# Reordering of the deformable-sampling pipeline across the tensor, scalar and vector engines, with an earlier far-offset flag and retuned warm-up matmuls

A Trainium2 kernel in raw Bass, reviewed for correctness before it was run.

## The reference

~~~python
import numpy as np
import jax
import jax.numpy as jnp
def _softmax(x, axis=-1):
    return jax.nn.softmax(x, axis=axis)
def _gelu(x):
    return jax.nn.gelu(x, approximate=True)
def _silu(x):
    return jax.nn.silu(x)
def _sigmoid(x):
    return jax.nn.sigmoid(x)
def _layernorm(x, axis=-1, eps=1e-05):
    m = jnp.mean(x, axis=axis, keepdims=True)
    v = jnp.var(x, axis=axis, keepdims=True)
    return (x - m) / jnp.sqrt(v + eps)
def _scatter_add(tgt, idx, src, axis=0):
    return tgt.at[idx].add(src)
def _segment_sum(src, seg, n):
    return jax.ops.segment_sum(src, seg, n)
kernel_name = 'mk_conv_attn_hybrid_d2_conv_nhwc128_r4_65f8a1'
def setup_inputs(seed: int=0):
    np.random.seed(seed)
    _w = jnp.asarray
    def _rec_inputs():
        import jax
        import jax.numpy as jnp
        _gk = jax.random.key(seed)
        x = -0.0002928 + 1 * jax.random.normal(jax.random.fold_in(_gk, 1), (8, 16, 16, 32), jnp.float32)
        return x
    x = _rec_inputs()
    def _L0_conv_setup():
        import jax, jax.numpy as jnp
        import numpy as np
        N, H, W, C, G, K = (8, 16, 16, 32, 8, 3)
        GC = C // G
        P = K * K
        PAD = DIL = STRIDE = 1
        OS = 1.0
        EPS = 1e-06
        H_IN, W_IN = (H + 2 * PAD, W + 2 * PAD)
        def _grid_sample_nhwc(img, grid):
            B, Hi, Wi, Cc = img.shape
            gx = (grid[..., 0] + 1.0) * (Wi * 0.5) - 0.5
            gy = (grid[..., 1] + 1.0) * (Hi * 0.5) - 0.5
            x0 = jnp.floor(gx)
            y0 = jnp.floor(gy)
            wx1 = gx - x0
            wy1 = gy - y0
            b = jnp.arange(B).reshape(B, 1, 1)
            def tap(xi, yi, wgt):
                valid = (xi >= 0) & (xi <= Wi - 1) & (yi >= 0) & (yi <= Hi - 1)
                xc = jnp.clip(xi, 0, Wi - 1).astype(jnp.int32)
                yc = jnp.clip(yi, 0, Hi - 1).astype(jnp.int32)
                return img[b, yc, xc] * (wgt * valid)[..., None]
            return tap(x0, y0, (1 - wx1) * (1 - wy1)) + tap(x0 + 1, y0, wx1 * (1 - wy1)) + tap(x0, y0 + 1, (1 - wx1) * wy1) + tap(x0 + 1, y0 + 1, wx1 * wy1)
        def _forward(x, w_in, b_in, dw_w, dw_b, ln_g, ln_b, w_off, b_off, w_msk, b_msk, w_out, b_out):
            n = x.shape[0]
            x_proj = x @ w_in + b_in
            x1 = jax.lax.conv_general_dilated(x, dw_w, (1, 1), [((K - 1) // 2,) * 2] * 2, dimension_numbers=('NHWC', 'HWIO', 'NHWC'), feature_group_count=C) + dw_b
            mu = jnp.mean(x1, -1, keepdims=True)
            var = jnp.mean((x1 - mu) ** 2, -1, keepdims=True)
            x1 = (x1 - mu) * jax.lax.rsqrt(var + EPS) * ln_g + ln_b
            x1 = jax.nn.gelu(x1, approximate=False)
            offset = x1 @ w_off + b_off
            mask = jax.nn.softmax((x1 @ w_msk + b_msk).reshape(n, H, W, G, P), axis=-1)
            ry = (DIL * (K - 1) // 2 + 0.5 + jnp.arange(H, dtype=jnp.float32) * STRIDE) / H_IN
            rx = (DIL * (K - 1) // 2 + 0.5 + jnp.arange(W, dtype=jnp.float32) * STRIDE) / W_IN
            ref = jnp.stack([jnp.broadcast_to(rx[None, :], (H, W)), jnp.broadcast_to(ry[:, None], (H, W))], -1)
            ks = jnp.arange(K, dtype=jnp.float32) * DIL - DIL * (K - 1) // 2
            gxk, gyk = jnp.meshgrid(ks, ks, indexing='ij')
            pts = jnp.stack([gxk / W_IN, gyk / H_IN], -1).reshape(P, 2)
            pts = jnp.tile(pts, (G, 1))
            loc = (ref[:, :, None, :] + pts[None, None, :, :] * OS).reshape(1, H, W, G * P * 2)
            snorm = jnp.tile(jnp.array([W_IN, H_IN], jnp.float32), G * P)
            loc = loc + offset * OS / snorm
            grids = (2.0 * loc - 1.0).reshape(n, H * W, G, P, 2)
            grids = grids.transpose(0, 2, 1, 3, 4).reshape(n * G, H * W, P, 2)
            x_pad = jnp.pad(x_proj, ((0, 0), (PAD, PAD), (PAD, PAD), (0, 0)))
            img = x_pad.reshape(n, H_IN, W_IN, G, GC).transpose(0, 3, 1, 2, 4).reshape(n * G, H_IN, W_IN, GC)
            sampled = _grid_sample_nhwc(img, grids)
            m = mask.reshape(n, H * W, G, P).transpose(0, 2, 1, 3).reshape(n * G, H * W, P)
            out = (sampled * m[..., None]).sum(2)
            out = out.reshape(n, G, H * W, GC).transpose(0, 2, 1, 3).reshape(n, H, W, C)
            return out @ w_out + b_out
        key = jax.random.key(seed)
        k = jax.random.split(key, 8)
        s = 0.02
        f = jnp.float32
        return {'x': jax.random.normal(k[0], (N, H, W, C), f), 'w_in': jax.random.normal(k[1], (C, C), f) * (1.0 / np.sqrt(C)), 'b_in': jnp.zeros((C,), f), 'dw_w': jax.random.normal(k[2], (K, K, 1, C), f) * s, 'dw_b': jnp.zeros((C,), f), 'ln_g': jnp.ones((C,), f), 'ln_b': jnp.zeros((C,), f), 'w_off': jax.random.normal(k[3], (C, G * P * 2), f) * s, 'b_off': jax.random.normal(k[4], (G * P * 2,), f) * s, 'w_msk': jax.random.normal(k[5], (C, G * P), f) * s, 'b_msk': jnp.zeros((G * P,), f), 'w_out': jax.random.normal(k[6], (C, C), f) * (1.0 / np.sqrt(C)), 'b_out': jnp.zeros((C,), f)}
    _L0_conv_all = _L0_conv_setup()
    _L0_conv_in = {k: v for k, v in _L0_conv_all.items() if k in ('w_in', 'b_in', 'dw_w', 'dw_b', 'ln_g', 'ln_b', 'w_off', 'b_off', 'w_msk', 'b_msk', 'w_out', 'b_out')}
    del _L0_conv_all
    def _L1_attn_setup():
        import jax, jax.numpy as jnp
        import numpy as np
        key = jax.random.key(seed)
        x = jax.random.normal(key, (4, 1024, 32), dtype=jnp.float32)
        return {'x': x}
    _L1_attn_all = _L1_attn_setup()
    _L1_attn_in = {k: v for k, v in _L1_attn_all.items() if k in ()}
    del _L1_attn_all
    def _L1_ffn_setup():
        import jax, jax.numpy as jnp
        import numpy as np
        B, N, D, C, E, K = (8, 2048, 32, 32, 8, 2)
        key = jax.random.key(seed)
        k0, k1, k2 = jax.random.split(key, 3)
        x = jax.random.normal(k0, (B, N, D), dtype=jnp.float32)
        router_w = jax.random.normal(k1, (D, E), dtype=jnp.float32) * 0.05
        router_b = jnp.zeros((E,), dtype=jnp.float32)
        expert_w = jax.random.normal(k2, (E, D, C), dtype=jnp.float32) * (1.0 / np.sqrt(D))
        expert_b = jnp.zeros((E, C), dtype=jnp.float32)
        return {'x': x, 'router_w': router_w, 'router_b': router_b, 'expert_w': expert_w, 'expert_b': expert_b}
    _L1_ffn_all = _L1_ffn_setup()
    _L1_ffn_in = {k: v for k, v in _L1_ffn_all.items() if k in ('router_w', 'router_b', 'expert_w', 'expert_b')}
    del _L1_ffn_all
    return {'x': x, 'L0_conv_w_in': _L0_conv_in['w_in'], 'L0_conv_b_in': _L0_conv_in['b_in'], 'L0_conv_dw_w': _L0_conv_in['dw_w'], 'L0_conv_dw_b': _L0_conv_in['dw_b'], 'L0_conv_ln_g': _L0_conv_in['ln_g'], 'L0_conv_ln_b': _L0_conv_in['ln_b'], 'L0_conv_w_off': _L0_conv_in['w_off'], 'L0_conv_b_off': _L0_conv_in['b_off'], 'L0_conv_w_msk': _L0_conv_in['w_msk'], 'L0_conv_b_msk': _L0_conv_in['b_msk'], 'L0_conv_w_out': _L0_conv_in['w_out'], 'L0_conv_b_out': _L0_conv_in['b_out'], 'L1_ffn_router_w': _L1_ffn_in['router_w'], 'L1_ffn_router_b': _L1_ffn_in['router_b'], 'L1_ffn_expert_w': _L1_ffn_in['expert_w'], 'L1_ffn_expert_b': _L1_ffn_in['expert_b']}
def reference(x, L0_conv_w_in, L0_conv_b_in, L0_conv_dw_w, L0_conv_dw_b, L0_conv_ln_g, L0_conv_ln_b, L0_conv_w_off, L0_conv_b_off, L0_conv_w_msk, L0_conv_b_msk, L0_conv_w_out, L0_conv_b_out, L1_ffn_router_w, L1_ffn_router_b, L1_ffn_expert_w, L1_ffn_expert_b):
    import jax
    import jax.numpy as jnp
    def _L0_conv_ref(x, w_in, b_in, dw_w, dw_b, ln_g, ln_b, w_off, b_off, w_msk, b_msk, w_out, b_out):
        import jax, jax.numpy as jnp
        import numpy as np
        N, H, W, C, G, K = (8, 16, 16, 32, 8, 3)
        GC = C // G
        P = K * K
        PAD = DIL = STRIDE = 1
        OS = 1.0
        EPS = 1e-06
        H_IN, W_IN = (H + 2 * PAD, W + 2 * PAD)
        def _grid_sample_nhwc(img, grid):
            B, Hi, Wi, Cc = img.shape
            gx = (grid[..., 0] + 1.0) * (Wi * 0.5) - 0.5
            gy = (grid[..., 1] + 1.0) * (Hi * 0.5) - 0.5
            x0 = jnp.floor(gx)
            y0 = jnp.floor(gy)
            wx1 = gx - x0
            wy1 = gy - y0
            b = jnp.arange(B).reshape(B, 1, 1)
            def tap(xi, yi, wgt):
                valid = (xi >= 0) & (xi <= Wi - 1) & (yi >= 0) & (yi <= Hi - 1)
                xc = jnp.clip(xi, 0, Wi - 1).astype(jnp.int32)
                yc = jnp.clip(yi, 0, Hi - 1).astype(jnp.int32)
                return img[b, yc, xc] * (wgt * valid)[..., None]
            return tap(x0, y0, (1 - wx1) * (1 - wy1)) + tap(x0 + 1, y0, wx1 * (1 - wy1)) + tap(x0, y0 + 1, (1 - wx1) * wy1) + tap(x0 + 1, y0 + 1, wx1 * wy1)
        def _forward(x, w_in, b_in, dw_w, dw_b, ln_g, ln_b, w_off, b_off, w_msk, b_msk, w_out, b_out):
            n = x.shape[0]
            x_proj = x @ w_in + b_in
            x1 = jax.lax.conv_general_dilated(x, dw_w, (1, 1), [((K - 1) // 2,) * 2] * 2, dimension_numbers=('NHWC', 'HWIO', 'NHWC'), feature_group_count=C) + dw_b
            mu = jnp.mean(x1, -1, keepdims=True)
            var = jnp.mean((x1 - mu) ** 2, -1, keepdims=True)
            x1 = (x1 - mu) * jax.lax.rsqrt(var + EPS) * ln_g + ln_b
            x1 = jax.nn.gelu(x1, approximate=False)
            offset = x1 @ w_off + b_off
            mask = jax.nn.softmax((x1 @ w_msk + b_msk).reshape(n, H, W, G, P), axis=-1)
            ry = (DIL * (K - 1) // 2 + 0.5 + jnp.arange(H, dtype=jnp.float32) * STRIDE) / H_IN
            rx = (DIL * (K - 1) // 2 + 0.5 + jnp.arange(W, dtype=jnp.float32) * STRIDE) / W_IN
            ref = jnp.stack([jnp.broadcast_to(rx[None, :], (H, W)), jnp.broadcast_to(ry[:, None], (H, W))], -1)
            ks = jnp.arange(K, dtype=jnp.float32) * DIL - DIL * (K - 1) // 2
            gxk, gyk = jnp.meshgrid(ks, ks, indexing='ij')
            pts = jnp.stack([gxk / W_IN, gyk / H_IN], -1).reshape(P, 2)
            pts = jnp.tile(pts, (G, 1))
            loc = (ref[:, :, None, :] + pts[None, None, :, :] * OS).reshape(1, H, W, G * P * 2)
            snorm = jnp.tile(jnp.array([W_IN, H_IN], jnp.float32), G * P)
            loc = loc + offset * OS / snorm
            grids = (2.0 * loc - 1.0).reshape(n, H * W, G, P, 2)
            grids = grids.transpose(0, 2, 1, 3, 4).reshape(n * G, H * W, P, 2)
            x_pad = jnp.pad(x_proj, ((0, 0), (PAD, PAD), (PAD, PAD), (0, 0)))
            img = x_pad.reshape(n, H_IN, W_IN, G, GC).transpose(0, 3, 1, 2, 4).reshape(n * G, H_IN, W_IN, GC)
            sampled = _grid_sample_nhwc(img, grids)
            m = mask.reshape(n, H * W, G, P).transpose(0, 2, 1, 3).reshape(n * G, H * W, P)
            out = (sampled * m[..., None]).sum(2)
            out = out.reshape(n, G, H * W, GC).transpose(0, 2, 1, 3).reshape(n, H, W, C)
            return out @ w_out + b_out
        return _forward(x, w_in, b_in, dw_w, dw_b, ln_g, ln_b, w_off, b_off, w_msk, b_msk, w_out, b_out)
    def _L1_attn_ref(x):
        import jax, jax.numpy as jnp
        import numpy as np
        scores = jnp.einsum('bsd,btd->bst', x, x)
        attn_weights = jax.nn.softmax(scores, axis=-1)
        return jnp.einsum('bst,btd->bsd', attn_weights, x)
    def _L1_ffn_ref(x, router_w, router_b, expert_w, expert_b):
        import jax, jax.numpy as jnp
        import numpy as np
        B, N, D, C, E, K = (8, 2048, 32, 32, 8, 2)
        router_probs = jax.nn.softmax(x @ router_w + router_b, axis=-1)
        top_p, top_i = jax.lax.top_k(router_probs, K)
        top_p = top_p / jnp.sum(top_p, axis=-1, keepdims=True)
        expert_out = jnp.einsum('bnd,edc->bnec', x, expert_w) + expert_b
        gathered = jnp.take_along_axis(expert_out, top_i[..., None], axis=2)
        return jnp.einsum('bnk,bnkc->bnc', top_p, gathered)
    def _gn(v, G=32, eps=1e-05):
        B_, H_, W_, C_ = v.shape
        g = v.reshape(B_, H_, W_, G, C_ // G)
        m = jnp.mean(g, axis=(1, 2, 4), keepdims=True)
        s = jnp.var(g, axis=(1, 2, 4), keepdims=True)
        return ((g - m) / jnp.sqrt(s + eps)).reshape(v.shape)
    def _ln_c(v, eps=1e-06):
        m = jnp.mean(v, axis=-1, keepdims=True)
        s = jnp.var(v, axis=-1, keepdims=True)
        return (v - m) / jnp.sqrt(s + eps)
    def _ln_t(v, eps=1e-05):
        m = jnp.mean(v, axis=-1, keepdims=True)
        s = jnp.var(v, axis=-1, keepdims=True)
        return (v - m) / jnp.sqrt(s + eps)
    def _to_tokens(v):
        B_, H_, W_, C_ = v.shape
        return v.reshape(B_, H_ * W_, C_)
    def _from_tokens(t, like):
        return t.reshape(like.shape)
    x = x + _L0_conv_ref(_gn(x), L0_conv_w_in, L0_conv_b_in, L0_conv_dw_w, L0_conv_dw_b, L0_conv_ln_g, L0_conv_ln_b, L0_conv_w_off, L0_conv_b_off, L0_conv_w_msk, L0_conv_b_msk, L0_conv_w_out, L0_conv_b_out)
    t = _to_tokens(x)
    t = t + _L1_attn_ref(_ln_t(t))
    t = t + _L1_ffn_ref(_ln_t(t), L1_ffn_router_w, L1_ffn_router_b, L1_ffn_expert_w, L1_ffn_expert_b)
    x = _from_tokens(t, x)
    return x
_drawn_inputs = setup_inputs
def setup_inputs(seed=0):
    import zlib
    import numpy as np
    out = dict(_drawn_inputs(seed))
    spreads = {'L0_conv_b_in': (0.0, 0.1),
     'L0_conv_dw_b': (0.0, 0.1),
     'L0_conv_ln_g': (1.0, 0.2),
     'L0_conv_ln_b': (0.0, 0.36),
     'L0_conv_b_msk': (0.0, 0.1),
     'L0_conv_b_out': (0.0, 0.1),
     'L1_ffn_router_b': (0.0, 0.1),
     'L1_ffn_expert_b': (0.0, 0.1)}
    factors = {}
    for name, (base, spread) in spreads.items():
        noise = np.random.default_rng([zlib.crc32(name.encode()), seed]).standard_normal(out[name].shape)
        drawn = base * np.exp(spread * noise) if base else spread * noise
        out[name] = jnp.asarray(drawn.astype(out[name].dtype))
    for name, factor in factors.items():
        out[name] = (out[name] * factor).astype(out[name].dtype)
    return out
~~~

## The kernel before

This version passed the check below.

Parts that the change does not touch are left out, as marked.

~~~python
from contextlib import ExitStack
import concourse.bass as bass
from concourse import mybir
F32 = mybir.dt.float32
I32 = mybir.dt.int32
ALU = mybir.AluOpType
ACT = mybir.ActivationFunctionType
AX = mybir.AxisListType.X
NI, H, W, C = 8, 16, 16, 32
P = NI * H
G, GC = 8, 4
K = 3
NP = K * K
NOFF, NMSK = 2 * NP * G, NP * G
NPROJ = NOFF + NMSK
PAD = 2 * NI
D = K
TW = 2 * K - 1
NX = 4
CHUNKS = tuple((x0, NX) for x0 in range(0, W, NX))
NCH = len(CHUNKS)
NJ = W * G
SLOTS = 3
PADY = K - 1
HP = H + 2 * PADY
VECTOR_PAIRS = ((0, 0), (0, 1), (1, 0), (0, 2), (1, 1), (1, 2))
POOL_PAIRS = ((2, 0), (2, 1), (2, 2))
PAIRS_OF_ROW = tuple(tuple((ky, ty - ky) for ky in range(K) if 0 <= ty - ky < D) for ty in range(TW))
PIECES = (((0, 2), (2, 5)), ((0, 5),), ((0, 5),), ((0, 5),), ((0, 2), (2, 4), (4, 5)))
HALVES = 2
GA = 2
GI = NI // GA
GT = GI * HALVES
NT = NI * HALVES
NE = 8
GN_EPS, CONV_EPS, LN_EPS = 1e-5, 1e-6, 1e-5
SCORE_BOUND = float(C)
LOG_EXP = "natural_log_exp_and_others"
OUT_OF_RACE = -1e30
WARM = {"start": 3, "group sums": 3, "squares": 2, "normalised": 1, "layer norm": 0,
        "projection weights": 1, "token norm": 12, "lnT": 2, "second norm": 3,
        "second norm, last group": 6, "ln2T": 2}
def bcast(ap, dim, n):
    shape = list(ap.shape)
    return ap.unsqueeze(dim).to_broadcast(shape[:dim] + [n] + shape[dim:])
def hybrid_block(nc, a, out):
    with ExitStack() as ctx:
        def sb(name, shape, dt=F32):
            return ctx.enter_context(nc.sbuf_tensor(name, shape, dt))
        def sem(name):
            return ctx.enter_context(nc.semaphore(name))
        x_rows = sb("x_rows", [P, W * C])
        x_tok = sb("x_tok", [P, GA, GI, HALVES, C])
        vec_rows = sb("vec_rows", [NP + 1, 4, C])
        ln_rows = sb("ln_rows", [2, 4, C])
        w_in4 = sb("w_in4", [P, C])
        w_out4 = sb("w_out4", [P, C])
# ... lines 58 to 60 left out
        expert_b8 = sb("expert_b8", [GT * NE, C])
        b_in_cols = sb("b_in_cols", [P, GC])
        b_out_all = sb("b_out_all", [P, C])
        router_b_row = sb("router_b_row", [1, NE])
        wide_ident = sb("wide_ident", [P, P + 2 * PAD])
        ident = wide_ident[:, PAD:PAD + P]
        same_channel = sb("same_channel", [P, C])
        chan_mean = sb("chan_mean", [P, 4, C])
        quad_mask = sb("quad_mask", [P, 4])
        tile_mask = sb("tile_mask", [GT * NE, GT])
        ones = sb("ones", [P, P])
        neg_bound = sb("neg_bound", [P, 1])
        minus_one = sb("minus_one", [P, 1])
# ... lines 74 to 167 left out
        ps = ctx.enter_context(nc.psum_tensor("ps", [P, 8, 512], F32))
        image_dram = nc.dram_tensor("image_dram", [P, W * C], F32).ap()
# ... lines 170 to 202 left out
        CHUNK_SLOT = (12, 8, 4, 0)
        COEF = (0, 2)
        MY = (4, 5)
        SAMPLED, SPARE = 6, 7
        CONV_OUT = PV = 3
        SCORE = (3, 4, 5, 6, 7, 0, 2, 1)
        EXPERT = (7, 0, 5, 6)
# ... lines 210 to 217 left out
        def my_bank(i):
            return pbank(MY[i % 2], K * NJ).rearrange("p (k j) -> p k j", k=K)
        def y_weights(engine, ky, dy, dst):
            return engine.tensor_tensor(dst, prob[:, ky:NP:K, :], hat[:, NP + ky:2 * NP:K, dy, :], ALU.mult)
        def x_weights(engine, ky, dy, rows):
            return engine.tensor_tensor(prod[:, ky, dy].rearrange("p (k d) j -> p k d j", d=D), bcast(rows, 2, D),
                                        hat[:, ky:NP:K, :, :], ALU.mult)
        def coef_rows(ty, t0, t1):
            b = COEF[ty % len(COEF)]
            return ps[:, b:b + 2, :].rearrange("p b j -> p (b j)")[:, t0 * P:t1 * P]
        def pieces_ready(ty, piece):
            return sum(len(p) for p in PIECES[:ty]) + piece + 1
        sampled = pbank(SAMPLED, GC * NJ).rearrange("p (c j) -> p j c", c=GC)
        def tokens_of(t, ga, side):
            return t.rearrange("n y (b s h) c -> s (y b) n (h c)", s=2, h=HALVES)[side, :, ga * GI:(ga + 1) * GI, :]
# ... lines 233 to 235 left out
        def _(sp):
# ... lines 237 to 241 left out
            sp.dma_start(proj_raw[0:96, NOFF:NPROJ], a["w_msk"].unsqueeze(0).to_broadcast([3, C, NMSK])).then_inc(proj_in, 16)
            sp.dma_start(b_in_cols[:, :], a["b_in"].rearrange("(g c) -> g c", c=GC).unsqueeze(0).to_broadcast([W, G, GC])
                         ).then_inc(b_in_in, 16)
            sp.dma_start(proj_raw[96:97, 0:NOFF], a["b_off"].unsqueeze(0)).then_inc(proj_in, 16)
# ... lines 246 to 250 left out
            for q in range(4):
                sp.dma_start(expert4[q * C:(q + 1) * C, :, :],
                             a["expert_w"].rearrange("e d c -> d e c")).then_inc(late_in, 16)
            sp.dma_start(expert_b8[:, :], a["expert_b"].unsqueeze(0).to_broadcast([GT, NE, C])).then_inc(late_in, 16)
            sp.dma_start(router4[:, :], a["router_w"].unsqueeze(0).to_broadcast([4, C, NE])).then_inc(late_in, 16)
            sp.dma_start(w_out4[:, :], a["w_out"].unsqueeze(0).to_broadcast([4, C, C])).then_inc(late_in, 16)
            sp.dma_start(router_b_row[:, :], a["router_b"].unsqueeze(0)).then_inc(late_in, 16)
            sp.wait_ge(image_ready, 1)
            for tx in (0, 1, 3, 4):
                lo, hi = max(0, G * (K - 1 - tx)), min(P, P + G * (K - 1 - tx))
                shift = G * (tx - (K - 1))
                sp.dma_start(images[lo:hi, tx, :, :, :], images[lo + shift:hi + shift, K - 1, :, :, :]).then_inc(img_in, 16)
            sp.wait_ge(flag_ready, 1)
            far = sp.value_load(flag[0:1, 0:1], min_val=0, max_val=1)
            with sp.If(far > 0):
                sp.dma_start(image_dram, x_proj[:, :]).then_inc(img_stored, 16)
                sp.wait_ge(img_stored, 16)
                sp.wait_ge(taps_used, TW)
                for n in range(NI):
                    sp.dma_start(image_all[n:P:NI, :, :],
                                 image_dram[n:P:NI, :].unsqueeze(0).to_broadcast([H, H, W * C])
                                 ).then_inc(img_spread, 16)
            sp.wait_ge(result_ready, 1)
            for side in range(2):
                sp.dma_start(tokens_of(out, 0, side), on_chip(result, 0, side)).then_inc(stored, 16)
            sp.wait_ge(result_ready, 2)
            sp.dma_start(tokens_of(out, 1, 0), on_chip(result, 1, 0)).then_inc(stored, 16)
            sp.wait_ge(stored, GA * 2 * 16)
        @block.gpsimd
        def _(g):
            count = [0]
# ... lines 282 to 285 left out
            def where(view, pattern, base, mult, op, fill):
                return g.affine_select(out=view, in_=view, compare_op=op, fill=fill, base=base,
                                       pattern=pattern, channel_multiplier=mult)
            g.memset(ones[:, :], 1.0).then_inc(ones_ready, 1)
            then(g.memset(wide_ident[:, :], 0.0))
            where(wide_ident[:, :], [[-1, P + 2 * PAD]], PAD, 1, ALU.not_equal, 1.0).then_inc(consts, 1)
# ... lines 292 to 306 left out
            g.wait_ge(w_in_in, 16)
            g.tensor_tensor(w_in_bd[:, :, :, :], bcast(w_in4[:, :].rearrange("p (g c) -> p c g", c=GC), 2, 4),
                            quad_mask[:, :].unsqueeze(1).unsqueeze(3).to_broadcast([P, GC, 4, G]),
                            ALU.mult).then_inc(w_in_ready, 1)
            then(g.memset(gT[:, 5, :], 0.0))
# ... lines 312 to 350 left out
            g.iota(pixel_no[:, :], [[1, W]], base=0, channel_multiplier=0,
                   allow_small_or_imprecise_dtypes=True).then_inc(late_ready, 1)
            for ch in range(NCH - 1):
                j = columns_of(ch)
# ... lines 355 to 361 left out
            def rows_for_vector(*numbers):
                for i in numbers:
                    y_weights(g, *VECTOR_PAIRS[i], my[:, VECTOR_PAIRS[i][0], VECTOR_PAIRS[i][1]]).then_inc(my_made, 1)
            def own_pair(i):
                ky, dy = POOL_PAIRS[i]
                then(y_weights(g, ky, dy, my[:, ky, dy]))
                x_weights(g, ky, dy, my[:, ky, dy]).then_inc(pool_weighted, 1)
            g.wait_ge(first_my, 1)
            rows_for_vector(1, 2, 3, 4)
# ... lines 371 to 386 left out
                for n in (NE * C // 2, NE * C // 4):
                    then(g.tensor_tensor(x[:, :, 0:n], x[:, :, 0:n], x[:, :, n:2 * n], ALU.add))
                g.tensor_tensor(moe[:, ga, q:q + 2, :, :].rearrange("p q h c -> p (q h) c"), x[:, :, 0:C], x[:, :, C:2 * C],
                                ALU.add).then_inc(pair_summed, 1)
        @block.tensor
        def _(pe):
            def keep_warm(bank, n):
                for _ in range(n):
                    pe.matmul(pbank(bank, P), ident, ident, start=True, stop=True)
            pe.wait_ge(consts, 1)
            keep_warm(7, WARM["start"])
            pe.wait_ge(x_in, 2 * 16)
            for b in range(4):
                ins = pe.transpose(pbank(4, P, b * P), x_rows[:, b * P:(b + 1) * P], ident)
            ins.then_inc(xT_done, 1)
            keep_warm(7, WARM["group sums"])
            pe.wait_ge(vec_in, 2 * 16)
            pe.transpose(pbank(1, NP + 1), vec_rows[:, :, :].rearrange("r q c -> r (q c)"),
                         ident[0:NP + 1, 0:NP + 1]).then_inc(vec_T, 1)
            def over_segments(at, even, odd):
                mean = chan_mean[:, :, :].rearrange("p q c -> p (q c)")
                pe.matmul(pbank(0, NI, at), mean, even, start=True, stop=False)
                return pe.matmul(pbank(0, NI, at), mean, odd, start=False, stop=True)
            pe.wait_ge(chan_mean_ready, 1)
            pe.wait_ge(x_summed, 1)
            over_segments(0, x_stats[:, :, 1], x_stats[:, :, 4]).then_inc(x_mean, 1)
            keep_warm(7, WARM["squares"])
            pe.wait_ge(x_segments, 1)
            over_segments(64, x_segvar[:, :, 0], x_segvar[:, :, 1]).then_inc(x_var, 1)
            pe.wait_ge(ln_in, 2 * 16)
            pe.transpose(pbank(5, 2), ln_rows[:, :, :].rearrange("r q c -> r (q c)"), ident[0:2, 0:2]).then_inc(ln_T, 1)
            pe.wait_ge(vec_cols_ready, 2)
            pe.wait_ge(centring_ready, 1)
            pe.matmul(pbank(2), conv_bias[:, :], bcast(centring[0:C, :], 1, W), start=True, stop=False,
                      skip_group_check=True)
            keep_warm(7, WARM["normalised"])
            pe.wait_ge(conv_w_ready, 1)
            pe.wait_ge(consts, 3)
            pe.wait_ge(x_normed, 1)
            for b in range(4):
                lo, hi = (1, 6) if b == 0 else (0, 5) if b == 3 else (0, 6)
                x0 = 4 * b - 1 + lo
                for dy in range(K):
                    ins = pe.matmul(pbank(2, (hi - lo) * C, x0 * C),
                                    xnT[:, b, dy:dy + H, :], conv_w[:, dy, lo:hi, :],
                                    start=False, stop=(b == 3 and dy == K - 1), skip_group_check=True)
            ins.then_inc(conv_done, 1)
            pe.wait_ge(ones_ready, 1)
            pe.wait_ge(w_in_ready, 1)
            for c in range(GC):
                for b in range(4):
                    ins = pe.matmul(ps[C * b:C * b + C, 3, c * P:(c + 1) * P], w_in_bd[:, c, :, :], xnT[:, b, 1:1 + H, :],
                                    start=(c == 0), stop=(c == GC - 1), skip_group_check=True)
            ins.then_inc(x_proj_done, 1)
            keep_warm(7, WARM["layer norm"])
            pe.wait_ge(conv_normed, 1)
            for t in range(6):
                n = min(3, W - 3 * t) * C
                bank, at = (0, t * P) if t < 2 else (1, (t - 2) * P)
                ins = pe.transpose(ps[0:n, bank, at:at + P], c_norm[:, 3 * C * t:3 * C * t + n], ident)
                if t in (1, 5):
                    ins.then_inc(conv_T, 1)
            keep_warm(7, WARM["projection weights"])
            pe.wait_ge(proj_w_ready, 1)
            for ch, (x0, nx) in enumerate(CHUNKS):
# ... lines 452 to 454 left out
                for i in range(nx):
                    x = x0 + i
                    ins = pe.matmul(proj_ps[:, CHUNK_SLOT[ch] + i, 0:NPROJ], gT[:, x // 3, :],
                                    proj_w[:, x % 3, :], start=True, stop=True)
                ins.then_inc(proj_done, 1)
            def add_weights(ty):
                if ty >= len(COEF):
                    pe.wait_ge(taps_ready, pieces_ready(ty - len(COEF), len(PIECES[ty - len(COEF)]) - 1))
                first = [True, True]
                for ky, dy in PAIRS_OF_ROW[ty]:
                    if (ky, dy) in VECTOR_PAIRS:
                        pe.wait_ge(vector_weighted, VECTOR_PAIRS.index((ky, dy)) + 1)
                    else:
                        pe.wait_ge(pool_weighted, POOL_PAIRS.index((ky, dy)) + 1)
                    for kx in range(K):
                        for dx in range(D):
                            tx = kx + dx
                            ins = pe.matmul(coef_rows(ty, tx, tx + 1), prod[:, ky, dy, kx * D + dx, :], ident,
                                            start=first[tx // 4], stop=((ky, dy) == PAIRS_OF_ROW[ty][-1] and kx == min(K - 1, tx)),
                                            is_transpose=True, skip_group_check=True)
                            first[tx // 4] = False
                ins.then_inc(coef_done, 1)
            def add_taps(ty):
                for piece, (t0, t1) in enumerate(PIECES[ty]):
                    pe.wait_ge(taps_ready, pieces_ready(ty, piece))
                    for tx in range(t0, t1):
                        for c in range(GC):
                            ins = pe.matmul(pbank(SAMPLED, NJ, c * NJ), taps[:, ty % SLOTS, tx, c, :], ident,
                                            start=(ty == 0 and tx == 0 and c == 0),
                                            stop=(ty == TW - 1 and tx == TW - 1), is_transpose=True,
                                            skip_group_check=True)
                ins.then_inc(taps_used, 1)
            add_weights(0)
            add_weights(1)
            add_taps(0)
            add_weights(2)
            add_taps(1)
            for c in range(GC):
                ins = pe.transpose(pbank(SPARE, P, c * P), image[:, c, :], ident)
            ins.then_inc(image_T, 1)
            add_weights(3)
            add_taps(2)
            add_weights(4)
            add_taps(3)
            pe.wait_ge(over_ready, 1)
            pe.wait_ge(x_proj_ready, 1)
            pe.matmul(ps[0:1, SPARE, 0:1], over_all[:, :], ones[:, 0:1], start=True, stop=True).then_inc(flag_sum, 1)
            add_taps(4)
            pe.wait_ge(flag_ready, 1)
            for half, bank in enumerate((SPARE, 0)):
                pe.wait_ge(samp_ready, half + 1)
                for b in range(2):
                    ins = pe.transpose(pbank(bank, P, b * P),
                                       samp[:, (2 * half + b) * 4 * G:(2 * half + b + 1) * 4 * G, :].rearrange("p j c -> p (j c)"), ident)
                ins.then_inc(samp_T, 1)
            pe.wait_ge(late_ready, 1)
            pe.wait_ge(sampT_ready, 1)
            pe.wait_ge(sampT_copied, 1)
            for ga in range(GA):
                for side in range(2):
                    out_ps = ps[64 * side:64 * side + 64, CONV_OUT + ga, 0:GT * C].rearrange("p (h n c) -> p h n c", h=HALVES, n=GI)
                    for n in range(GI):
                        ins = pe.matmul(out_ps[:, :, n, :], sampT[:, ga * GI + n, :, :],
                                        w_out_bd[:, 2 * side:2 * side + 2, :], start=True, stop=True)
                ins.then_inc(conv_out, 1)
            keep_warm(7, WARM["token norm"])
            def channels_first(bank, src, ga):
                for h in range(HALVES):
                    i = ga * GT + h * GI
                    t = pe.transpose(pbank(bank, P, h * P), src[:, i:i + GI, :], ident)
                return t
            def scores(ga):
                for h in range(HALVES):
                    for q in range(GI):
                        ins = pe.matmul(pbank(SCORE[ga * GI + q], 2 * P, h * 2 * P), lnT[q * C:(q + 1) * C, ga, h, :],
                                        lnT[q * C:(q + 1) * C, ga, :, :], start=True, stop=True)
                        if h == HALVES - 1:
                            ins.then_inc(scores_done, 1)
            def weighted(ga):
                pe.wait_ge(exp_done, (ga + 1) * GI)
                for h in range(HALVES):
                    for q in range(GI):
                        ins = pe.matmul(ps[q * C:(q + 1) * C, PV + ga, 0:HALVES * P], tok_ln[:, ga * GT + h * GI + q, :],
                                        probs[:, ga * GI + q, h, :], start=(h == 0), stop=(h == HALVES - 1))
                ins.then_inc(pv_done, 1)
            def att_to_tokens(ga):
                pe.wait_ge(attT_ready, ga + 1)
                for h in range(HALVES):
                    ins = pe.transpose(pbank(PV + ga, P, (HALVES + h) * P), attT[:, ga, h * P:(h + 1) * P], ident)
                ins.then_inc(att_done, 1)
            def router_bias():
                pe.matmul(pbank(1, GT * NE), ones[0:1, :], bcast(router_b_row[:, :], 1, GT), start=True,
                          stop=False, skip_group_check=True)
            def router(ga):
                pe.wait_ge(ln2T_ready, ga + 1)
# ... lines 550 to 553 left out
            def residual(ga):
# ... lines 555 to 557 left out
                pe.wait_ge(gate_ready, ga + 1)
                pe.transpose(ps[0:GT * NE, PV + ga, 2 * P:3 * P], gate[:, g, :], ident).then_inc(gateT_done, 1)
                pe.wait_ge(gateT_ready, ga + 1)
                pe.matmul(total, gateT[:, ga, :], expert_b_bd[:, :, :], start=True, stop=False)
                pe.matmul(total, ident, tok2[:, g, :], start=False, stop=True).then_inc(residual_done, 1)
            def experts(ga):
                for q in range(GI):
# ... lines 565 to 577 left out
            for ga in range(GA):
                weighted(ga)
                att_to_tokens(ga)
            keep_warm(7, WARM["second norm"])
            pe.wait_ge(late_ready, 4)
            router_bias()
# ... lines 584 to 586 left out
            experts(0)
            keep_warm(2, WARM["second norm, last group"])
            pe.wait_ge(tok2_normed, 2)
            channels_first(2, tok2_ln, 1).then_inc(ln2T_done, 1)
            keep_warm(PV + 1, WARM["ln2T"])
            router_bias()
            router(1)
# ... lines 594 to 597 left out
        def _(act):
# ... lines 599 to 607 left out
            for i, name in enumerate(("ln_g", "ln_b")):
                act.dma_start(ln_rows[i:i + 1, :, :],
                              a[name].unsqueeze(0).unsqueeze(0).to_broadcast([1, 4, C])).then_inc(ln_in, 16)
            act.preload_act_table_set(LOG_EXP)
            act.wait_ge(consts, 2)
            act.wait_ge(vec_T, 1)
            for xi in range(4):
                q = slice(32 * xi, 32 * xi + 32)
                act.activation(tap_cols[q, :, xi:xi + K], ps[q, 1, 0:NP].rearrange("p (d s) -> p d s", s=K)[:, :, ::-1],
                               ACT.Copy).then_inc(tap_cols_ready, 1)
            act.activation(vec_cols[:, :], pbank(1, 1, NP), ACT.Copy).then_inc(vec_cols_ready, 1)
            act.wait_ge(vec_cols_ready, 1)
            act.wait_ge(ones_ready, 1)
            act.activation(conv_bias[:, :], ones[0:C, :], ACT.Copy, scale=vec_cols[0:C, 0:1]).then_inc(vec_cols_ready, 1)
            act.wait_ge(x_var, 1)
            inv_sqrt(gn_rstd[:, :], gn_ln[:, :], pbank(0, NI, 64), eps[:, 0:1], 1.0).then_inc(gn_rstd_ready, 1)
            act.wait_ge(ln_T, 1)
            act.activation(ln_cols[:, :], pbank(5, 2), ACT.Copy).then_inc(ln_cols_ready, 1)
            act.wait_ge(conv_done, 1)
            act.activation(c_sq[:, :], pbank(2), ACT.Square).then_inc(conv_squared, 1)
            act.wait_ge(conv_summed, 1)
            inv_sqrt(c_rstd[:, :], c_ln[:, :], c_sum[:, :], eps[:, 1:2], 1.0 / C).then_inc(conv_rstd_ready, 1)
            act.preload_act_table(ACT.Gelu)
            act.wait_ge(consts, 4)
            act.wait_ge(ln_cols_ready, 1)
            for lo, hi, n in ((0, 2, 96), (2, 5, 96), (5, 6, 32)):
                act.wait_ge(conv_T, 1 if lo == 0 else 2)
                at = (lo if lo == 0 else lo - 2) * P
                act.activation(gT[0:n, lo:hi, :].rearrange("p t j -> p (t j)"),
                               ps[0:n, 0 if lo == 0 else 1, at:at + (hi - lo) * P], ACT.Gelu,
                               bias=ln_cols[0:n, 1:2], scale=ln_cols[0:n, 0:1]
                               ).then_inc(gT_ready, 1)
            act.preload_act_table_set(LOG_EXP)
            def exponentials(ch):
                act.wait_ge(logits_read, ch + 1)
                act.activation(prob[:, :, columns_of(ch)], prob[:, :, columns_of(ch)], ACT.Exp).then_inc(probs_ready, 1)
            def magnitudes(ch):
                act.activation(absoff[:, :, columns_of(ch)].rearrange("p s (x g) -> p x s g", g=G), offsets_of(ch),
                               ACT.Abs).then_inc(abs_ready, 1)
            def lower_hats(ch):
                act.activation(hats_of(ch, 0), offsets_of(ch), ACT.Relu, scale=-1.0).then_inc(lower_ready, 1)
            exponentials(0)
            act.wait_ge(upper_ready, 1)
            for ch in range(NCH):
                magnitudes(ch)
                lower_hats(ch)
                if ch + 1 < NCH:
                    exponentials(ch + 1)
                    act.wait_ge(upper_ready, ch + 2)
            for i in range(1, len(VECTOR_PAIRS)):
                ky, dy = VECTOR_PAIRS[i]
                act.wait_ge(my_made, i)
                if i >= 2:
                    act.wait_ge(vector_weighted, i - 1)
                act.activation(my_bank(i), my[:, ky, dy], ACT.Copy).then_inc(my_ready, 1)
            act.wait_ge(image_T, 1)
            act.activation(x_proj[:, :].rearrange("p (j c) -> p c j", c=GC), pbank(SPARE).rearrange("p (c j) -> p c j", c=GC),
                           ACT.Copy).then_inc(x_proj_ready, 1)
            act.wait_ge(middle_ready, NCH - 1)
            act.wait_ge(last_hats, 1)
            act.activation(absoff[:, :, :], absoff[:, :, :], ACT.Relu,
                           bias=minus_one[:, :], accum_out=over_all[:, :]).then_inc(over_ready, 1)
            act.wait_ge(samp_T, 1)
            act.activation(sampT[:, :, :, 0:2].rearrange("p n y b -> p b y n"),
                           pbank(SPARE, 2 * P).rearrange("p (b y n) -> p b y n", b=2, n=NI),
                           ACT.Copy).then_inc(sampT_ready, 1)
            def squares(ga, centred, squared):
                g = slice(ga * GT, (ga + 1) * GT)
                act.wait_ge(centred, ga + 1)
                act.activation(tok_q[:, g, :], tok_c[:, g, :], ACT.Square).then_inc(squared, 1)
            def deviation(ga, summed, times, ready):
                g = slice(ga * GT, (ga + 1) * GT)
                act.wait_ge(summed, times)
                inv_sqrt(tok_r[:, g], tok_d[:, g], tok_v[:, g], eps[:, 0:1], 1.0 / C).then_inc(ready, 1)
            def exp_scores(n):
                act.wait_ge(scores_done, n + 1)
                act.activation(probs[:, n, :, :].rearrange("p h s -> p (h s)"), pbank(SCORE[n]), ACT.Exp,
                               bias=neg_bound[:, :]).then_inc(exp_done, 1)
            def keep_attT():
                act.wait_ge(pv_done, GA)
                act.activation(attT[:, 1, :], pbank(PV + 1, HALVES * P), ACT.Copy).then_inc(attT_ready, 1)
            def keep_ln2T(ga):
                act.wait_ge(ln2T_done, ga + 1)
                act.activation(ln2T[:, ga, :, :].rearrange("p h t -> p (h t)"), pbank(2, 2 * P), ACT.Copy
                               ).then_inc(ln2T_ready, 1)
            def gap_exponential(ga):
# ... lines 694 to 696 left out
            def keep_gateT(ga):
                act.wait_ge(gateT_done, ga + 1)
                act.activation(gateT[:, ga, :], ps[0:GT * NE, PV + ga, 2 * P:3 * P], ACT.Copy).then_inc(gateT_ready, 1)
            squares(0, tok_centred, tok_squared)
            squares(1, tok_centred, tok_squared)
            deviation(0, tok_summed, 1, tok_rstd_ready)
            deviation(1, tok_summed, 2, tok_rstd_ready)
            for n in range(NI):
                exp_scores(n)
            squares(0, tok2_centred, tok2_squared)
            keep_attT()
            deviation(0, tok2_summed, 1, tok2_rstd_ready)
            keep_ln2T(0)
            squares(1, tok2_centred, tok2_squared)
            deviation(1, tok2_summed, 2, tok2_rstd_ready)
            gap_exponential(0)
# ... lines 713 to 719 left out
        def _(v):
# ... lines 721 to 726 left out
            then(v.tensor_reduce(same_channel[:, :], ident.rearrange("p (q c) -> p c q", c=C), AX, ALU.add))
            v.tensor_scalar(chan_mean[:, :, :], bcast(same_channel[:, :], 1, 4), 1.0 / 8, None, ALU.mult).then_inc(chan_mean_ready, 1)
            v.tensor_scalar(centring[:, :], same_channel[:, :], -1.0 / C, None, ALU.add).then_inc(centring_ready, 1)
            v.wait_ge(xT_done, 1)
            xT = pbank(4).rearrange("p (b y n) -> p b y n", b=4, n=NI)
# ... lines 732 to 746 left out
            v.tensor_tensor(xnT[:, :, 1:1 + H, :], xc,
                            gn_rstd[:, :].unsqueeze(1).unsqueeze(1).to_broadcast([P, 4, H, NI]), ALU.mult).then_inc(x_normed, 1)
            v.wait_ge(conv_squared, 1)
            v.tensor_reduce(c_sum[:, :], c_sq[:, :].rearrange("p (x c) -> p x c", c=C), AX, ALU.add).then_inc(conv_summed, 1)
            v.wait_ge(conv_rstd_ready, 1)
            v.tensor_tensor(c_norm[:, :].rearrange("p (x c) -> p x c", c=C),
# ... lines 753 to 756 left out
            v.wait_ge(edges_ready, 1)
            v.tensor_tensor(image, pbank(3).rearrange("p (c j) -> p c j", c=GC), bcast(b_in_cols[:, :], 2, P),
                            ALU.add).then_inc(image_ready, 1)
            def mask_logits(ch):
# ... lines 761 to 768 left out
            def upper_hats(ch):
                v.tensor_scalar(hats_of(ch, 2), offsets_of(ch), 0.0, None, ALU.max).then_inc(upper_ready, 1)
            def products(ty):
                v.wait_ge(coef_done, ty + 1)
                if ty >= SLOTS:
                    v.wait_ge(taps_used, ty - SLOTS + 1)
                for t0, t1 in PIECES[ty]:
                    v.tensor_tensor(taps[:, ty % SLOTS, t0:t1, :, :],
                                    bcast(coef_rows(ty, t0, t1).rearrange("p (t j) -> p t j", j=P), 2, GC),
                                    images[:, t0:t1, :, ty:ty + H, :].rearrange("p t c y n -> p t c (y n)"),
                                    ALU.mult).then_inc(taps_ready, 1)
            def weights(i):
                if i > 0:
                    v.wait_ge(my_ready, i)
                x_weights(v, *VECTOR_PAIRS[i], my_bank(i)).then_inc(vector_weighted, 1)
            for ch in range(NCH):
                mask_logits(ch)
                upper_hats(ch)
            j = columns_of(NCH - 1)
            v.wait_ge(abs_ready, NCH)
            v.tensor_scalar(hat[:, :, 1, j], absoff[:, :, j], -1.0, 1.0, ALU.mult, ALU.add).then_inc(last_hats, 1)
            v.wait_ge(last_hats, 1)
            v.wait_ge(upper_ready, NCH)
            v.wait_ge(probs_ready, NCH)
            v.wait_ge(lower_ready, NCH)
            v.wait_ge(middle_ready, NCH - 1)
            y_weights(v, *VECTOR_PAIRS[0], my_bank(0)).then_inc(first_my, 1)
            v.wait_ge(first_my, 1)
            weights(0)
            weights(1)
            weights(2)
            v.wait_ge(img_in, 4 * 16)
            products(0)
            products(1)
            weights(3)
            weights(4)
            products(2)
            weights(5)
            products(3)
            products(4)
            v.wait_ge(den_ready, 1)
            v.reciprocal(rden[:, :], den[:, :]).then_inc(rden_ready, 1)
            v.wait_ge(flag_sum, 1)
            v.tensor_scalar(flag[:, :], ps[0:1, SPARE, 0:1], 0.0, None, ALU.is_gt).then_inc(flag_ready, 1)
            v.wait_ge(flag_ready, 1)
            far = v.value_load(flag[0:1, 0:1], min_val=0, max_val=1)
            with v.If(far > 0):
                v.wait_ge(img_spread, NI * 16)
                v.wait_ge(late_ready, 4)
                v.wait_ge(taps_used, TW)
                v.tensor_scalar(row_no[:, :], part_no[:, :], NI.bit_length() - 1, None, ALU.logical_shift_right)
                v.drain()
                v.tensor_copy(row_f[:, :], row_no[:, :])
                v.memset(gen_acc[:, :], 0.0)
                v.drain()
                v.tensor_scalar(gen_ky[:, :], coord_ky[:, :], row_f[:, :], None, ALU.add)
                v.tensor_tensor(gen_x[:, :, :], hat[:, 0:NP, 2, :], hat[:, 0:NP, 0, :], ALU.subtract)
                v.tensor_tensor(gen_y[:, :, :], hat[:, NP:2 * NP, 2, :], hat[:, NP:2 * NP, 0, :], ALU.subtract)
                v.drain()
# ... lines 828 to 838 left out
                with v.Fori(0, H) as yy:
# ... lines 840 to 843 left out
                    with v.Fori(0, W) as xx:
# ... lines 845 to 850 left out
                        pixel = image_flat[:, bass.ds(yy * (W * C) + xx * C, C)]
                        v.tensor_tensor(gen_p[:, :].rearrange("p (x g c) -> p x g c", x=W, c=GC),
                                        bcast(gen_a[:, :].rearrange("p (x g) -> p x g", g=G), 3, GC),
                                        bcast(pixel.rearrange("p (g c) -> p g c", c=GC), 1, W), ALU.mult)
                        v.drain()
                        v.tensor_tensor(gen_acc[:, :], gen_acc[:, :], gen_p[:, :], ALU.add)
# ... lines 857 to 859 left out
            v.drain().then_inc(far_done, 1)
            v.wait_ge(taps_used, TW)
            v.wait_ge(far_done, 1)
            v.wait_ge(rden_ready, 1)
            for half in range(2):
                j = slice(half * NJ // 2, (half + 1) * NJ // 2)
                v.tensor_tensor(samp[:, j, :], sampled[:, j, :], bcast(rden[:, j], 2, GC), ALU.mult).then_inc(samp_ready, 1)
            v.wait_ge(samp_T, 2)
            v.tensor_copy(sampT[:, :, :, 2:4].rearrange("p n y b -> p b y n"),
                          pbank(0, 2 * P).rearrange("p (b y n) -> p b y n", b=2, n=NI)).then_inc(sampT_copied, 1)
            def group(ga):
                return slice(ga * GT, (ga + 1) * GT)
            def centre(ga, src, centred):
# ... lines 873 to 977 left out
_ARGS = {"x": "x", "L0_conv_w_in": "w_in", "L0_conv_b_in": "b_in", "L0_conv_dw_w": "dw_w",
# ... lines 979 to 982 left out
def kernel(**inputs):
# ... lines 984 to 988 left out
    for name, short in _ARGS.items():
        arr = np.ascontiguousarray(inputs[name])
        arrays[f"in_{short}"] = arr
        aps[short] = nc.dram_tensor(f"in_{short}", arr.shape, F32, kind="ExternalInput").ap()
    out = nc.dram_tensor("out_dram", (NI, H, W, C), F32, kind="ExternalOutput").ap()
# ... lines 994 to 996 left out
~~~

## The change

The change shortens the critical path of the sampling section. Weight pairs are accumulated in the order in which they become ready, the far-offset flag is computed while taps are still being summed, and the image transpose and `x_proj` copy move behind it. The layer-norm vector transpose moves off the path to the convolution. More warm-up matmuls, including a new batch during the hat computation, keep the tensor engine's clock up until the first weights arrive.

~~~diff
--- before.py
+++ after.py
@@ -24,9 +24,9 @@
 PADY = K - 1
 HP = H + 2 * PADY
 VECTOR_PAIRS = ((0, 0), (0, 1), (1, 0), (0, 2), (1, 1), (1, 2))
 POOL_PAIRS = ((2, 0), (2, 1), (2, 2))
-PAIRS_OF_ROW = tuple(tuple((ky, ty - ky) for ky in range(K) if 0 <= ty - ky < D) for ty in range(TW))
+PAIRS_OF_ROW = (((0, 0),), ((0, 1), (1, 0)), ((0, 2), (2, 0), (1, 1)), ((2, 1), (1, 2)), ((2, 2),))
 PIECES = (((0, 2), (2, 5)), ((0, 5),), ((0, 5),), ((0, 5),), ((0, 2), (2, 4), (4, 5)))
 HALVES = 2
 GA = 2
 GI = NI // GA
@@ -36,9 +36,9 @@
 GN_EPS, CONV_EPS, LN_EPS = 1e-5, 1e-6, 1e-5
 SCORE_BOUND = float(C)
 LOG_EXP = "natural_log_exp_and_others"
 OUT_OF_RACE = -1e30
-WARM = {"start": 3, "group sums": 3, "squares": 2, "normalised": 1, "layer norm": 0,
+WARM = {"start": 5, "group sums": 5, "squares": 4, "normalised": 1, "hats": 26, "layer norm": 0,
         "projection weights": 1, "token norm": 12, "lnT": 2, "second norm": 3,
         "second norm, last group": 6, "ln2T": 2}
 def bcast(ap, dim, n):
     shape = list(ap.shape)
@@ -262,8 +262,9 @@
                 sp.dma_start(images[lo:hi, tx, :, :, :], images[lo + shift:hi + shift, K - 1, :, :, :]).then_inc(img_in, 16)
             sp.wait_ge(flag_ready, 1)
             far = sp.value_load(flag[0:1, 0:1], min_val=0, max_val=1)
             with sp.If(far > 0):
+                sp.wait_ge(x_proj_ready, 1)
                 sp.dma_start(image_dram, x_proj[:, :]).then_inc(img_stored, 16)
                 sp.wait_ge(img_stored, 16)
                 sp.wait_ge(taps_used, TW)
                 for n in range(NI):
@@ -398,12 +399,12 @@
             pe.wait_ge(x_in, 2 * 16)
             for b in range(4):
                 ins = pe.transpose(pbank(4, P, b * P), x_rows[:, b * P:(b + 1) * P], ident)
             ins.then_inc(xT_done, 1)
-            keep_warm(7, WARM["group sums"])
             pe.wait_ge(vec_in, 2 * 16)
             pe.transpose(pbank(1, NP + 1), vec_rows[:, :, :].rearrange("r q c -> r (q c)"),
                          ident[0:NP + 1, 0:NP + 1]).then_inc(vec_T, 1)
+            keep_warm(7, WARM["group sums"])
             def over_segments(at, even, odd):
                 mean = chan_mean[:, :, :].rearrange("p q c -> p (q c)")
                 pe.matmul(pbank(0, NI, at), mean, even, start=True, stop=False)
                 return pe.matmul(pbank(0, NI, at), mean, odd, start=False, stop=True)
@@ -412,10 +413,8 @@
             over_segments(0, x_stats[:, :, 1], x_stats[:, :, 4]).then_inc(x_mean, 1)
             keep_warm(7, WARM["squares"])
             pe.wait_ge(x_segments, 1)
             over_segments(64, x_segvar[:, :, 0], x_segvar[:, :, 1]).then_inc(x_var, 1)
-            pe.wait_ge(ln_in, 2 * 16)
-            pe.transpose(pbank(5, 2), ln_rows[:, :, :].rearrange("r q c -> r (q c)"), ident[0:2, 0:2]).then_inc(ln_T, 1)
             pe.wait_ge(vec_cols_ready, 2)
             pe.wait_ge(centring_ready, 1)
             pe.matmul(pbank(2), conv_bias[:, :], bcast(centring[0:C, :], 1, W), start=True, stop=False,
                       skip_group_check=True)
@@ -430,8 +429,10 @@
                     ins = pe.matmul(pbank(2, (hi - lo) * C, x0 * C),
                                     xnT[:, b, dy:dy + H, :], conv_w[:, dy, lo:hi, :],
                                     start=False, stop=(b == 3 and dy == K - 1), skip_group_check=True)
             ins.then_inc(conv_done, 1)
+            pe.wait_ge(ln_in, 2 * 16)
+            pe.transpose(pbank(5, 2), ln_rows[:, :, :].rearrange("r q c -> r (q c)"), ident[0:2, 0:2]).then_inc(ln_T, 1)
             pe.wait_ge(ones_ready, 1)
             pe.wait_ge(w_in_ready, 1)
             for c in range(GC):
                 for b in range(4):
@@ -483,25 +484,26 @@
                                             start=(ty == 0 and tx == 0 and c == 0),
                                             stop=(ty == TW - 1 and tx == TW - 1), is_transpose=True,
                                             skip_group_check=True)
                 ins.then_inc(taps_used, 1)
+            keep_warm(SPARE, WARM["hats"])
             add_weights(0)
             add_weights(1)
             add_taps(0)
             add_weights(2)
+            pe.wait_ge(over_ready, 1)
+            pe.matmul(ps[0:1, SPARE, 0:1], over_all[:, :], ones[:, 0:1], start=True, stop=True).then_inc(flag_sum, 1)
             add_taps(1)
+            add_weights(3)
+            add_weights(4)
+            add_taps(2)
+            pe.wait_ge(flag_ready, 1)
             for c in range(GC):
                 ins = pe.transpose(pbank(SPARE, P, c * P), image[:, c, :], ident)
             ins.then_inc(image_T, 1)
-            add_weights(3)
-            add_taps(2)
-            add_weights(4)
             add_taps(3)
-            pe.wait_ge(over_ready, 1)
+            add_taps(4)
             pe.wait_ge(x_proj_ready, 1)
-            pe.matmul(ps[0:1, SPARE, 0:1], over_all[:, :], ones[:, 0:1], start=True, stop=True).then_inc(flag_sum, 1)
-            add_taps(4)
-            pe.wait_ge(flag_ready, 1)
             for half, bank in enumerate((SPARE, 0)):
                 pe.wait_ge(samp_ready, half + 1)
                 for b in range(2):
                     ins = pe.transpose(pbank(bank, P, b * P),
@@ -620,12 +622,12 @@
             act.wait_ge(ones_ready, 1)
             act.activation(conv_bias[:, :], ones[0:C, :], ACT.Copy, scale=vec_cols[0:C, 0:1]).then_inc(vec_cols_ready, 1)
             act.wait_ge(x_var, 1)
             inv_sqrt(gn_rstd[:, :], gn_ln[:, :], pbank(0, NI, 64), eps[:, 0:1], 1.0).then_inc(gn_rstd_ready, 1)
+            act.wait_ge(conv_done, 1)
+            act.activation(c_sq[:, :], pbank(2), ACT.Square).then_inc(conv_squared, 1)
             act.wait_ge(ln_T, 1)
             act.activation(ln_cols[:, :], pbank(5, 2), ACT.Copy).then_inc(ln_cols_ready, 1)
-            act.wait_ge(conv_done, 1)
-            act.activation(c_sq[:, :], pbank(2), ACT.Square).then_inc(conv_squared, 1)
             act.wait_ge(conv_summed, 1)
             inv_sqrt(c_rstd[:, :], c_ln[:, :], c_sum[:, :], eps[:, 1:2], 1.0 / C).then_inc(conv_rstd_ready, 1)
             act.preload_act_table(ACT.Gelu)
             act.wait_ge(consts, 4)
@@ -653,21 +655,24 @@
                 lower_hats(ch)
                 if ch + 1 < NCH:
                     exponentials(ch + 1)
                     act.wait_ge(upper_ready, ch + 2)
-            for i in range(1, len(VECTOR_PAIRS)):
+            def keep_rows(i):
                 ky, dy = VECTOR_PAIRS[i]
                 act.wait_ge(my_made, i)
                 if i >= 2:
                     act.wait_ge(vector_weighted, i - 1)
                 act.activation(my_bank(i), my[:, ky, dy], ACT.Copy).then_inc(my_ready, 1)
-            act.wait_ge(image_T, 1)
-            act.activation(x_proj[:, :].rearrange("p (j c) -> p c j", c=GC), pbank(SPARE).rearrange("p (c j) -> p c j", c=GC),
-                           ACT.Copy).then_inc(x_proj_ready, 1)
+            for i in range(1, 5):
+                keep_rows(i)
             act.wait_ge(middle_ready, NCH - 1)
             act.wait_ge(last_hats, 1)
             act.activation(absoff[:, :, :], absoff[:, :, :], ACT.Relu,
                            bias=minus_one[:, :], accum_out=over_all[:, :]).then_inc(over_ready, 1)
+            keep_rows(5)
+            act.wait_ge(image_T, 1)
+            act.activation(x_proj[:, :].rearrange("p (j c) -> p c j", c=GC), pbank(SPARE).rearrange("p (c j) -> p c j", c=GC),
+                           ACT.Copy).then_inc(x_proj_ready, 1)
             act.wait_ge(samp_T, 1)
             act.activation(sampT[:, :, :, 0:2].rearrange("p n y b -> p b y n"),
                            pbank(SPARE, 2 * P).rearrange("p (b y n) -> p b y n", b=2, n=NI),
                            ACT.Copy).then_inc(sampT_ready, 1)
@@ -798,19 +803,19 @@
             weights(1)
             weights(2)
             v.wait_ge(img_in, 4 * 16)
             products(0)
-            products(1)
             weights(3)
             weights(4)
+            products(1)
+            weights(5)
             products(2)
-            weights(5)
+            v.wait_ge(flag_sum, 1)
+            v.tensor_scalar(flag[:, :], ps[0:1, SPARE, 0:1], 0.0, None, ALU.is_gt).then_inc(flag_ready, 1)
             products(3)
-            products(4)
             v.wait_ge(den_ready, 1)
             v.reciprocal(rden[:, :], den[:, :]).then_inc(rden_ready, 1)
-            v.wait_ge(flag_sum, 1)
-            v.tensor_scalar(flag[:, :], ps[0:1, SPARE, 0:1], 0.0, None, ALU.is_gt).then_inc(flag_ready, 1)
+            products(4)
             v.wait_ge(flag_ready, 1)
             far = v.value_load(flag[0:1, 0:1], min_val=0, max_val=1)
             with v.If(far > 0):
                 v.wait_ge(img_spread, NI * 16)
~~~

## The check

The check is the build for the chip, then a run in the instruction-level simulator with its race detector on. The run must end, and the outputs must be finite and agree with the reference within bounds. The ways it can end:

A. it passes
B. a data race: two accesses to the same memory (SBUF, PSUM or DRAM) that nothing orders, a PSUM bank conflict among them
C. a semaphore race: a wait that different increments can meet, or an increment or clear that is not ordered with a wait and can change what the wait sees
D. deadlock or hang: instructions wait on each other for ever, whether the build finds the cycle, the simulator stops, or the run times out
E. NaN or inf turns up in an output or on the way
F. wrong values: finite, but they differ from the reference by more than the check allows
G. a read of memory that was never written or still holds another tile's data, or an access out of bounds
H. the build refuses the kernel: no space, an operand or instruction that the hardware rules do not allow, or a check of the builder such as low-precision accumulation
I. the chip stops the program with an error

## The review, before the run

**Least trusted place: `keep_warm(SPARE, WARM["hats"])`.** `SPARE` is bank 7. The call issues 26 matmuls into `pbank(7, P)`, columns 0–127 on all partitions, straight after the projection loop and with no wait of its own.

The projections fill all eight banks. `CHUNK_SLOT = (12, 8, 4, 0)` with `NX = 4` gives 16 slots, which must be 256 columns wide in `ps`, so two slots share a bank. Chunk 0 takes slots 12–15, which are banks 6 and 7. Slot 14 (x = 2) is bank 7, columns 0–215, and its 144 offsets are columns 0–143. The warm-up writes land on 128 of them.

The readers of those columns are:
- Vector: `upper_hats(0)`, through `offsets_of(0)`.
- Scalar: `magnitudes(0)` and `lower_hats(0)`, also through `offsets_of(0)`.
- Vector: `mask_logits(0)` reads the rest of the same slot, so it shares the bank.

What could order them before the warm-up? The reads announce themselves through `upper_ready`, `abs_ready`, `lower_ready` and `logits_read`. None of these is waited on by the tensor engine in the visible code.

Lines 452–454 are hidden and unchanged. They most likely wait on `gT_ready` and `image_ready`. Scalar signals `gT_ready` before `exponentials(0)`, and vector signals `image_ready` before `mask_logits(0)`, so neither covers these reads. The old code needed no wait there, because each chunk owns its banks.

The first wait that covers the reads is `vector_weighted` inside `add_weights(0)`. Vector reaches it only after `probs_ready`, `lower_ready` and `upper_ready` have all reached `NCH`. The warm-up sits just before that wait. Previously bank 7 was next written by the image transposes, well after it.

By rough timing, chunk 0 may be read before the twelve fp32 matmuls of chunks 1–3 finish, so the values could come out right. No semaphore guarantees it. The Trainium skill's PSUM page says a tensor write alongside a scalar or vector read of one bank and quadrant is a collision, and asks for a semaphore guard by bank.

**Checked and found sound**
- `PAIRS_OF_ROW`: the same pairs in a new order. The first pair of each row still starts both coefficient banks at tx = 0 and tx = 4, and `stop` follows the last pair.
- Vector order: `add_weights(2)` needs `vector_weighted` 5, and `weights(4)` precedes `products(1)`. `add_weights(3)` needs 6, and `weights(5)` precedes `products(2)`. There is no cycle.
- Coefficient banks: `add_weights(3)` waits for row 1's products and `add_weights(4)` for row 2's, through `pieces_ready`.
- Tap slots: `products(3)` needs `taps_used` 1 and `products(4)` needs 2. `add_taps(0)` and `add_taps(1)` come early enough.
- MY banks: `keep_rows(5)` waits for `vector_weighted` 4, so `weights(3)` has left that bank.
- Flag: `over_ready` needs only `middle_ready` 3 and `last_hats`. The flag matmul follows `add_weights(2)`. Vector reads it after `products(2)`, and the image transposes wait on `flag_ready`.
- Bank 7 afterwards: scalar copies the image after `image_T`, and the sample transposes wait on `x_proj_ready`.
- Far branch: the new `sp.wait_ge(x_proj_ready, 1)` restores an order once carried by `flag_sum`. Offsets have a spread of roughly 0.1, so the branch should not run.
- `ln_T`: bank 5 is read into `ln_cols` before Gelu, and chunk 1 follows Gelu.
- The `vec_T` move and the larger start, group-sum and square warm-ups touch a bank 7 that nobody reads yet.
- `den_ready` is now waited on before `products(4)`. The Pool code is partly hidden, but nothing visible makes it wait for that product.
- No new dtype, shape or allocation appears. Numerics change only in summation order.

**Chances:** A 9%, B 84%, C 1%, D 2%, E 0.5%, F 2%, G 0.5%, H 0.5%, I 0.5%.

Forecast: B.

## The result

The version failed with a data race.

~~~text
PsumBankConflict: PSUM bank conflict (core 0): PE WRITE(ps) and the earlier DVE READ(ps) both use PSUM bank 7, partitions 0-31, and nothing orders them: the earlier instruction is DVE instruction #23 and engine PE is only synchronized with DVE instructions through #20. Two engines may not access one 2048-byte PSUM bank within the same 32-partition quadrant at the same time, reads included and whether or not their bytes overlap (here partitions 0-127 on DVE and 0-127 on PE): the bank is one single-ported RAM per partition and the hardware does not arbitrate. On trn2 the NEFF runs to completion and NRT reports TRAINIUM_NC_ERROR_TYPE_PSUM_COLLISION (NRT_EXEC_COMPLETED_WITH_ERR, code 1004), a colliding read can return corrupted data and a colliding Activation or DVE write is mostly dropped; measured for every pairing of a PE write, an Activation read or write and a DVE read or write in one block, clean across quadrants and across banks. Order the two with a semaphore wait, or put them on different banks. (neuron-cc's scheduler fences such pairs, in a pass concourse does not run; Tile serializes the accesses to each PSUM bank.)
Prior Instruction I-884 : DVE TensorScalarPtr out=[dt.float32@hat_set+256:[[6912, 128], [8, 4], [384, 18], [1, 8]]] in=[dt.float32@ps_set+3072:[[4096, 128], [256, 4], [1, 144]], 0] op0=AluOpType.max reverse0=False op1=AluOpType.bypass reverse1=False apply_transpose=False is_tensor_scalar_addr=False is_scalar_tensor_tensor=False is_tensor_tensor_scan=False negate_second_output=False  update:S[upper_ready]++1
Current Instruction I-329 :  PE Matmult out=[dt.float32@ps_set+3584:[[4096, 128], [1, 128]]] in=[dt.float32@wide_ident_set+16:[[160, 128], [1, 128]], dt.float32@wide_ident_set+16:[[160, 128], [1, 128]]] start_tensor_calc=True stop_tensor_calc=True tile_size=(128, 128) tile_position=(0, 0) 
~~~

## The repair

A later version passed the same check. Against the failing version:

~~~diff
--- before.py
+++ after.py
@@ -479,18 +479,20 @@
                 for piece, (t0, t1) in enumerate(PIECES[ty]):
                     pe.wait_ge(taps_ready, pieces_ready(ty, piece))
                     for tx in range(t0, t1):
                         for c in range(GC):
                             ins = pe.matmul(pbank(SAMPLED, NJ, c * NJ), taps[:, ty % SLOTS, tx, c, :], ident,
                                             start=(ty == 0 and tx == 0 and c == 0),
                                             stop=(ty == TW - 1 and tx == TW - 1), is_transpose=True,
                                             skip_group_check=True)
                 ins.then_inc(taps_used, 1)
+            pe.wait_ge(upper_ready, 1)
+            pe.wait_ge(lower_ready, 1)
             keep_warm(SPARE, WARM["hats"])
             add_weights(0)
             add_weights(1)
             add_taps(0)
             add_weights(2)
             pe.wait_ge(over_ready, 1)
             pe.matmul(ps[0:1, SPARE, 0:1], over_all[:, :], ones[:, 0:1], start=True, stop=True).then_inc(flag_sum, 1)
             add_taps(1)
             add_weights(3)
~~~

## Why

**The fault.** The change adds `keep_warm(SPARE, WARM["hats"])` just before `add_weights(0)`, with no wait of its own. `SPARE` is 7, so 26 matmuls write `pbank(7, P)`.

Bank 7 is still live at that point. `CHUNK_SLOT = (12, 8, 4, 0)` puts chunk 0 in slots 12 to 15. The tool's read operand `ps_set+3072:[[4096, 128], [256, 4], [1, 144]]` shows slots 256 columns wide, starting at 12 × 256 = 3072. Slots 14 and 15 are therefore bank 7, which starts at 7 × 512 = 3584.

The reported reader is a maximum with a scalar that updates `upper_ready` and reads from slot 12. That is `upper_hats(0)`: chunk 0 alone starts at 3072. The reported writer covers 3584 to 3711 and takes `wide_ident` at offset 16 (`PAD`) for both operands, which fits `ident, ident` in `keep_warm`. The earlier warm-ups on bank 7 precede the projections and the later ones follow the waits in `add_weights`, so this is the new batch.

The two also overlap in bytes. Slot 14 holds offsets in 3584 to 3727, and the warm-up overwrites 128 of those 144 columns for x = 2.

**Why nothing orders them.** The tool says PE is synchronized with DVE only through #20, while the read is #23. The first tensor-engine wait that covers the read is `vector_weighted` inside `add_weights(0)`, one step too late. Vector reaches `weights(0)` only after `upper_ready`, `lower_ready` and `probs_ready` have reached `NCH`. In the old code bank 7 was next written by the image transposes, after that wait, so no guard was needed.

Scalar has the same exposure: `magnitudes(0)` and `lower_hats(0)` read `offsets_of(0)`. The tool stopped at the vector read, so that pair was not reported.

**The repair.** It adds two lines, and both concern this fault.
- `pe.wait_ge(upper_ready, 1)` orders the warm-up after `upper_hats(0)`, the reported read. `mask_logits(0)` comes earlier on the same engine.
- `pe.wait_ge(lower_ready, 1)` orders it after `lower_hats(0)` and, by scalar program order, after `magnitudes(0)`.

Count 1 is enough, because only chunk 0 uses bank 7. No cycle arises: the tensor engine has already issued every projection by then. This is a cure, since every chunk 0 read visible in the code now finishes before the bank is overwritten.

By the code, `lower_ready` 1 already implies `upper_ready` 1, because scalar waits for `upper_ready` before `magnitudes(0)`. Whether the `lower_ready` wait alone would satisfy the detector is not shown by the runs here. Nor is the first wait alone.

The reordered pairs, flag, `ln_T`, image transpose and far-branch wait are unchanged in the repaired version, which passed. They have nothing to do with this failure.

**Not settled.** The body of `mask_logits` and the waits before the projections are left out, so which wait carries the tensor engine to #20 is unknown. Whether the failing version's values would have differed is also not shown.

## On a chip

Yes, it could do harm: the Trainium skill's PSUM page says a tensor write meeting a vector or scalar read in one bank and quadrant is not arbitrated, can return wrong data and ends with status 1004, and the tool message says the same. By the code the bytes overlap as well, so a late reader would find identity values in place of 128 of the 144 offset columns for x = 2. Whether the accesses would actually meet depends on timing, which no chip run here shows.

## The review in hindsight

The review was right in letter and place. The step that decided it was mapping slots to banks, "Chunk 0 takes slots 12–15, which are banks 6 and 7", and then listing who reads bank 7 and which waits the tensor engine has made by then. It named `upper_hats(0)`, the reader the tool reported, and the two scalar readers that the repair's `lower_ready` wait covers.

It also found that the first covering wait, `vector_weighted` in `add_weights(0)`, sits just after the warm-up. It marked its guess about the left-out waits as a guess. It did not let the remark that values "could come out right" by timing stand in for an order. Two of its cleared points are loosely worded, without bearing on the result: the `vec_T` transpose writes bank 1, not bank 7, and `over_ready` also follows `keep_rows(1)` to `keep_rows(4)` in scalar program order.

## What to carry to other kernels

A warm-up matmul whose result nobody uses is still a PSUM write. When one is added or moved, work out which bank it lands in, list every earlier reader and writer of that bank on every other engine, and find the wait that covers each before the new line. A wait that once protected the bank's next write does not protect a write placed ahead of it. Count by bank and quadrant, since disjoint columns do not help.
